# A change to a kernel

A Trainium2 kernel in raw Bass. Each change is traced through the code before it is run; then its result is given, and at the end why.

## The inputs

The reference program's inputs, by name, type and shape:

~~~text
L0_attn_x: float32 [4, 1024, 256]
L0_attn_Wq: float32 [256, 256]
L0_attn_Wk: float32 [256, 256]
L0_attn_Wv: float32 [256, 256]
L0_ffn_theta: float32 [256, 256]
L0_ffn_phi: float32 [256, 256]
L0_ffn_theta_noise: float32 [256, 256]
L0_ffn_phi_noise: float32 [256, 256]
L1_attn_w_qkv: float32 [3, 16, 16, 256]
L1_attn_w_o: float32 [256, 256]
L1_ffn_w1_w: float32 [1024, 256]
L1_ffn_w1_s: float32 [1024]
L1_ffn_w2_w: float32 [1024, 256]
L1_ffn_w2_s: float32 [1024]
L1_ffn_h1_w: float32 [1024, 1024]
L1_ffn_h1_s: float32 [1024]
L1_ffn_h2_w: float32 [1024, 1024]
L1_ffn_h2_s: float32 [1024]
L1_ffn_w3_w: float32 [256, 1024]
L1_ffn_w3_s: float32 [256]
~~~

## The kernel

This version passes the check below. Parts that the changes do not touch are left out, as marked.

~~~python
from contextlib import ExitStack
import concourse.bass as bass
import numpy as np
from concourse import mybir
B, S, D = 4, 1024, 256
HID = 1024
H, DK = 16, 16
P = 128
BANK = 512
KC = D // P
HC = HID // P
ST = S // P
HALF = 4
# ... lines 14 to 34 left out
G = 4
NST = 4
STEPS = [(c, j) for c in range(S // BANK) for j in range(4 * (c + 1))]
NS = len(STEPS)
LEAD = NS + 5
# ... lines 40 to 46 left out
GRP = 4
# ... lines 48 to 60 left out
    def wait_ge(self, sem, value):
        if value > self.met.get(sem.name, 0):
            self.met[sem.name] = value
            self.e.wait_ge(sem, value)
class Ring:
    def __init__(self, banks):
        self.banks, self.turn, self.holder, self.bank, self.before = list(banks), 0, {}, {}, {}
    def take(self, unit):
        b = self.banks[self.turn % len(self.banks)]
        self.turn += 1
# ... lines 71 to 79 stand in the diff
def order_first():
    out, outs = [], []
    pre = [[("stats1", b, h) for h in range(2)] for b in range(B)]
    out += [("stats1", 0, 0), ("stats1", 0, 1), ("weights1",), ("xload", 2), ("apply1", 0, 0), ("apply1", 0, 1),
            ("tr1", 0, 0, 0), ("tr1", 0, 0, 1), ("stats1", 1, 0), ("tr1", 0, 1, 0), ("tr1", 0, 1, 1)]
    def project(b):
        return ([("val1", b, t) for t in range(0, ST, 2)] + [("qk1", b, half, c) for half in range(2) for c in range(KC)])
    vals = project(0)[:ST // 2]
    out += vals[:1] + [("fold1", 0), ("fold1", 1)] + vals[1:] + project(0)[ST // 2:] + [("apply1", 1, 0)]
# ... lines 89 to 91 left out
    for b in range(B):
        side = [[] for _ in range(ST)]
        if b + 1 < B:
            n = b + 1
            p = project(n)
            side = [[("tr1", n, 0, 0), ("tr1", n, 0, 1), ("stats1", n, 1), p[4]], [p[5], ("apply1", n, 1)],
                    [("tr1", n, 1, 0), ("tr1", n, 1, 1)], [p[0]], [p[6]], [p[1], p[7]], [p[2]], [p[3]]]
        if b + 2 < B:
            side[ST - 2].append(("stats1", b + 2, 0))
            side[ST - 1].append(("apply1", b + 2, 0))
        for i in range(ST):
# ... lines 103 to 110 left out
            if n:
                out.append(("weigh1", pb, pi))
                if pi % HALF == HALF - 1:
                    outs += [("ostats1", pb, pi // HALF), None, ("oapply1", pb, pi // HALF)]
            if outs:
                if outs[0]:
                    out.append(outs[0])
                    if outs[0][0] == "oapply1":
                        out.append(("add1", *outs[0][1:]))
                outs = outs[1:]
            if trig:
                out.append(trig.pop(0))
                if not trig:
                    out += [("rload", loads.pop(0)), ("rload", loads.pop(0))]
            else:
                if rnd:
                    out.append(("weighed", rnd.pop(0)))
                    if loads:
                        out.append(("rload", loads.pop(0)))
    for n in rnd:
        out.append(("weighed", n))
        if loads:
            out.append(("rload", loads.pop(0)))
    out += [("rden1", B - 1, ST - 1), ("turn1", B - 1, ST - 1, 0), ("turn1", B - 1, ST - 1, 1), ("weigh1", B - 1, ST - 1)]
# ... lines 135 to 174 stand in the diff
                ("apply3", b, half, 1), ("tr3", b, half, 0), ("tr3", b, half, 1)]
    def proj(b, half):
        return [("qk3", b, half, m, c) for m in range(2) for c in range(KC)] + [("val3", b, half, t) for t in (0, 2)]
    follow = {"tr3": "trsplit3", "qk3": "qksplit3", "unturn3": "attn3", "otr3": "otrsplit3", "putmax3": "sendmax3"}
    first = {"tr3": "trlo3", "qk3": "qklo3"}
    out, late = [("weights3",)], []
    def run(units):
        for u in units:
# ... lines 183 to 192 left out
    def at(steps, units):
        for step, unit in zip(steps, units, strict=True):
# ... lines 195 to 202 left out
    for b in range(B):
        s0, end = b * G * NS, (b + 1) * G * NS
# ... lines 205 to 208 left out
        second = (7, 4, 5, 6, 8, 9, 10, 13, 14) if b + 1 < B else (7, 4, 6, 5, 7, 8, 9, 12, 13)
        at([end + n for n in (-4, -4, -2, -1, 0, 1, 2, 5, 6, *second)], post)
# ... lines 211 to 217 left out
    for s in range(-LEAD, total + 18):
        step = []
        steps.append(step)
        products, units, ahead = [], [], divmod(s + LEAD, NS) if s + LEAD < total else None
        for pair in range(2):
            if ahead:
                i, k0, width = MAXBLOCKS[ahead[1]]
                products += [("score3", *ahead, pair, side) for side in range(2)]
                units.append(("max3", *ahead, pair))
            if 0 <= s < total:
                products += [("st3", s, pair, side) for side in range(2)]
        if 0 <= s < total and STEPS[s % NS][1] * P >= STEPS[s % NS][0] * BANK:
            units.append(("mask3", s))
        if 0 <= s - 2 < total:
            units.append(("pv3", s - 2))
        finish, late = late, []
        for u in products + finish + units + plan.get(s, []):
            step.append(u)
            if u[0] in follow:
                late.append((follow[u[0]], *u[1:]))
            if u[0] == "oapply3" and u[3]:
                step.append(("add3", *u[1:3]))
# ... lines 240 to 244 left out
def order_third_and_fourth():
    out, steps = order_third()
    for s in range(-LEAD, SPLIT):
        out += steps.pop(0)
# ... lines 249 to 255 left out
    for k in range(LEAD):
        out += steps.pop(0)
        out += gates.pop(0) if k else [("tr4", 0, 0), ("trlo4", 0, 0), ("tr4", 0, 1), ("trlo4", 0, 1)]
    out += sum(gates, [])
    rest = steps
    def ahead(n):
        return [[("stats4", n)], [("apply4", n)],
                [("tr4", n, 0), ("trlo4", n, 0), ("tr4", n, 1), ("trlo4", n, 1)], []]
    side = ahead(1)
    for layer in range(2):
        for half in range(2):
            for c in range(HC):
                if rest:
                    units = rest.pop(0)
                    out += units + [("h2load",)] * (("pv3", STEPS3 - 1) in units)
# ... lines 271 to 274 left out
            out += side.pop(0)
    out += [u for oc in range(GRP) for u in (("silu4", 1, oc), ("gate4", 1, oc))]
    for n in range(1, 2 * B):
# ... lines 278 to 281 left out
        outs = [("ostats4", n - 1), ("oapply4", n - 1), ("add4", n - 1)]
# ... lines 283 to 285 left out
        side = [side[0], side[1] + outs[:1], side[2] + outs[1:], []]
        for layer in range(2):
            for half in range(2):
                out.append(("dense4", n, layer, half))
                out += side.pop(0)
# ... lines 291 to 293 left out
    return out + [("ostats4", 2 * B - 1), ("oapply4", 2 * B - 1), ("add4", 2 * B - 1), ("done4",)]
def sandwich(nc, x_in, wq0, wk0, wv0, theta, phi, theta_n, phi_n, wqkvT, woT, w1T, w2T, h1T, h2T,
             w3T, s1, s2, sh1, sh2, s3, out):
    ctx = ExitStack()
    with ctx:
        orders = {"first": order_first(), "second": order_second(), "fourth": order_third_and_fourth()}
        count, at, of_kind = {}, {}, {}
        for name in orders:
            for unit in orders[name]:
                group = GROUPS.get(unit[0], unit[0])
                count[group] = count.get(group, 0) + 1
                at[(name, "end") if unit == ("end",) else unit] = count[group]
                of_kind.setdefault(unit[0], []).append(unit)
        hands_back = {"tr1": "dve", "fold1": "dve", "qk1": "dve", "val1": "dve", "centre": "dve", "turn1": "dve", "weigh1": "act",
                      "tr2": "dve trlo2", "tile2": "act", "tr3": "act", "qk3": "act", "val3": "act",
                      "st3": "act", "putmax3": "dve sendmax3", "unturn3": "dve attn3", "otr3": "act", "wo3": "act",
                      "max3": "dve", "keep3": "dve", "tr4": "all", "tsilu4": "dve", "silu4": "act", "gate4": "dve", "dense4": "act", "last4": "dve"}
# ... lines 311 to 315 left out
        for unit in orders["second"]:
            if unit[0] in hands_back:
                ring2.take(unit)
        for unit in orders["fourth"]:
# ... lines 320 to 331 left out
            elif unit[0] in ("tr4", "tsilu4", "silu4", "gate4", "last4"):
# ... lines 333 to 335 left out
        last_st3 = {s: max((("st3", s, *head) for head in HEADS), key=at.get) for s in range(B * G * NS)}
        def stacked(g):
            return sem(f"stacked {g % NST}"), 16 * 12 * (g // NST + 1 + (g % NST == 0))
        splits = [u for u in orders["fourth"] if u[0] in ("tr3", "qk3", "otr3") and (u[0] == "otr3" or u[1])]
        split_of = {"tr3": "trsplit3", "qk3": "qksplit3", "otr3": "otrsplit3"}
# ... lines 341 to 344 left out
        def split_done(kind, b, *unit):
            return done("pool", split_of[kind], b, *unit) if b else done("dve", {"tr3": "trlo3", "qk3": "qklo3"}[kind], b, *unit)
# ... lines 347 to 351 left out
        def done(engine, *unit):
            return sem(f"{engine} {GROUPS.get(unit[0], unit[0])}"), at[unit]
        def nth(engine, kind, n):
            if n >= 0 and kind in GROUPS:
                return done(engine, *of_kind[kind][n])
            return sem(f"{engine} {GROUPS.get(kind, kind)}"), max(n + 1, 0)
        def mark(engine, kind):
            return sem(f"{engine} {GROUPS.get(kind, kind)}"), 1
        def back(ring, unit):
# ... lines 361 to 364 left out
            if before[0] in ("tr3", "qk3") and before[1] == 0:
                engine = {"tr3": "dve trlo3", "qk3": "dve qklo3"}[before[0]]
            if engine == "all":
                engine = "dve trlo4" if fast_form["now"] else "act tr4"
            if before[0] == "dense4":
                return sem("act dense4"), GRP * (at[before[:-1]] - 1) + before[-1] + 1
            engine, _, kind = engine.partition(" ")
            return done(engine, *((kind,) + before[1:] if kind else before))
        class Tally:
# ... lines 374 to 378 left out
            def last(self):
# ... lines 380 to 390 left out
        moments = {way: [sb(ctx, f"{name}_{way}", [P, HALF, *more]) for name, more in
                         (("stat", [6]), ("mv", [2]), ("var", []), ("rstd", []), ("term", []))] for way in ("in", "out")}
# ... lines 393 to 400 left out
        with ExitStack() as ph:
            y1 = sb(ph, "y1", [P, 2, HALF, D])
            flat_y = y1[:, :, :, :].rearrange("p h t d -> p (h t d)")
            xT1 = [[sb(ph, f"xT0_{i}{k}", [P, KC, S], f32r) for k in ("hi", "lo")] for i in range(2)]
            qT = [[sb(ph, f"qT{i}_{k}", [P, KC, S], f32r) for k in ("hi", "lo")] for i in range(2)]
            wm = [sb(ph, f"wm_{k}", [P, KC, D], f32r) for k in ("hi", "lo")]
# ... lines 407 to 416 left out
        with ExitStack() as ph:
            rstd2 = sb(ph, "rstd2", [P, 2 * B, HALF])
            y2 = sb(ph, "y2", [P, 2, HALF, D])
# ... lines 420 to 490 left out
        def perform(order, does):
            for unit in orders[order]:
                if unit[0] in does:
                    does[unit[0]](*unit[1:])
        def barrier(e, w, name, *own):
            for wait in own:
                w.wait_ge(*wait)
            e.drain().then_inc(sem("layers"), 1)
            w.wait_ge(sem("layers"), 5 * at[(name, "end")])
# ... lines 500 to 515 left out
        def tensor(e):
# ... lines 517 to 525 left out
            def tr1(b, h, c):
# ... lines 527 to 529 left out
                w.wait_ge(*done("dve", "apply1", b, h))
# ... lines 531 to 533 left out
                m.then_inc(*mark("pe", "tr1"))
# ... lines 535 to 541 left out
            def qk1(b, h, c):
# ... lines 543 to 545 left out
                w.wait_ge(*done("dve", "tr1", b, h, 1))
                cols = slice(h * BANK, (h + 1) * BANK)
                mm3(psum[:, ring1.bank[u], :],
                    [((wm[0][:, k, c * P:(c + 1) * P], wm[1][:, k, c * P:(c + 1) * P]),
                      (X[0][:, k, cols], X[1][:, k, cols])) for k in range(KC)]).then_inc(*mark("pe", "qk1"))
            def val1(b, t):
# ... lines 552 to 555 left out
                w.wait_ge(*done("dve", "tr1", b, 1, 1))
# ... lines 557 to 561 left out
            def scores1(b, i):
# ... lines 563 to 566 left out
                w.wait_ge(*done("dve", "qk1", b, 1, 1))
# ... lines 568 to 600 left out
            perform("first", {"centre": centre, "tr1": tr1, "fold1": fold1, "qk1": qk1, "val1": val1, "scores1": scores1, "turn1": turn1, "weigh1": weigh1,
                              "end": lambda: barrier(e, w, "first")})
            def tr2(n, c):
# ... lines 604 to 608 left out
                m.then_inc(*mark("pe", "tr2"))
            def tile2(n, t):
                u = ("tile2", n, t)
                T, tok = xT2[n % 2], slice(t * P, (t + 1) * P)
                w.wait_ge(*back(ring2, u))
                w.wait_ge(*done("dve", "trlo2", n, 1))
                mm3(psum[:, ring2.bank[u], :], [((T[0][:, c, tok], T[1][:, c, tok]), (trig[0][:, c, :], trig[1][:, c, :]))
                                                for c in range(KC)]).then_inc(*mark("pe", "tile2"))
            def verdict():
                w.wait_ge(*done("dve", "verdict"))
                e.matmul(psum[0:1, 0, 0:1], cnt[:, :], one[:, :], start=True, stop=True).then_inc(*mark("pe", "verdict"))
            perform("second", {"tr2": tr2, "tile2": tile2, "verdict": verdict, "end": lambda: barrier(e, w, "second")})
            def tr3(b, h, c):
# ... lines 622 to 629 left out
                m.then_inc(*mark("pe", "tr3"))
            def qk3(b, h, m, c):
                u = ("qk3", b, h, m, c)
                w.wait_ge(*done("dve", "weights3"))
                w.wait_ge(*back(ring3, u))
                w.wait_ge(*split_done("tr3", b, h, 1))
                o = m * D + c * P
                mm3(psum[:, ring3.bank[u], :], [((wa[0][:, k, o:o + P], wa[1][:, k, o:o + P]), (xT3[0][:, k, :], xT3[1][:, k, :]))
                                                for k in range(KC)]).then_inc(*mark("pe", "qk3"))
            def val3(b, h, t):
                u = ("val3", b, h, t)
                w.wait_ge(*back(ring3, u))
                w.wait_ge(*split_done("tr3", b, h, 1))
# ... lines 643 to 647 left out
            def begin3():
                w.wait_ge(*done("dve", "trlo3", 0, 1, 1))
# ... lines 650 to 706 left out
            def wo3(b, h, t):
                u = ("wo3", b, h, t)
                w.wait_ge(*back(ring3, u))
                w.wait_ge(*done("pool", "otrsplit3", b, h, t))
# ... lines 711 to 715 left out
            thirds = {"tr3": tr3, "qk3": qk3, "val3": val3, "begin3": begin3, "score3": score3, "putmax3": putmax3, "st3": st3,
                      "pv3": pv3, "unturn3": unturn3, "otr3": otr3, "wo3": wo3}
            def fourth(f):
                split = "dve trlo4" if f.fast else "act tr4"
                def ready4(*unit):
                    engine, _, kind = split.partition(" ")
                    return done(engine, kind, *unit)
                def tr4(n, c):
                    u = ("tr4", n, c)
# ... lines 725 to 728 left out
                    m.then_inc(*mark("pe", "tr4"))
                def gated(kind, name, n, oc):
                    u = (kind, n, oc)
                    w.wait_ge(sem(f"load {name}"), 16)
                    w.wait_ge(*back(ring4, u))
                    bank, cols, last = ring4.bank[u], slice(oc * P, (oc + 1) * P), (KC - 1, len(f.parts) - 1)
                    for c in range(KC):
                        w.wait_ge(*ready4(n, c))
                        for k, xT in enumerate(f.xT):
                            m = e.matmul(psum[:, bank, :], f.W[name][:, c, cols], xT[n % 2][:, c, :], start=(c, k) == (0, 0),
                                         stop=(c, k) == last)
                    m.then_inc(*mark("pe", kind))
                def hidden(i, n, layer, c):
                    kind = ("gate4", "dense4", "dense4")[layer]
                    if kind == "gate4":
# ... lines 744 to 746 left out
                    if f.fast:
                        return nth("dve", f"{kind} lo", nr)
                    return nth("dve", "gate4", nr) if kind == "gate4" else nth("act", "dense4", nr)
                def part4(n, layer, half, c):
                    i, name = (n + layer) % 2, ("h1", "h2")[layer]
                    w.wait_ge(sem(f"load {name}"), 16)
                    ocs, last = range(half * GRP, (half + 1) * GRP), (HC - 1, len(f.parts) - 1)
                    w.wait_ge(*hidden(i, n, layer, c))
                    for q, oc in enumerate(ocs):
# ... lines 756 to 758 left out
                        for k, h in enumerate(f.hid[i]):
                            m = e.matmul(psum[:, ring4.bank[u], :], f.W[name][:, c, oc * P:(oc + 1) * P], h[:, c, :],
                                         start=(c, k) == (0, 0), stop=(c, k) == last)
# ... lines 762 to 766 left out
                def last4(n, t):
                    u = ("last4", n, t)
                    i, tok, last = n % 2, slice(t * P, (t + 1) * P), (HC - 1, len(f.parts) - 1)
                    w.wait_ge(sem("load w3"), 16)
                    w.wait_ge(*back(ring4, u))
                    for c in range(HC):
                        w.wait_ge(*hidden(i, n, 2, c))
                        for k, h in enumerate(f.hid[i]):
                            m = e.matmul(psum[:, ring4.bank[u], 0:D], h[:, c, tok], f.W["w3"][:, c, :], start=(c, k) == (0, 0),
                                         stop=(c, k) == last)
                    m.then_inc(*mark("pe", "last4"))
                perform("fourth", {**thirds, "tr4": tr4, "silu4": lambda n, oc: gated("silu4", "w1", n, oc), "part4": part4,
# ... lines 779 to 781 left out
        def scalar(e):
# ... lines 783 to 788 left out
            def tr1(b, h, c):
                w.wait_ge(*done("pe", "tr1", b, h, c))
                if b > 1:
                    w.wait_ge(*done("pe", "scores1", b - 2, ST - 1))
                e.activation(xT1[b % 2][0][:, c, h * BANK:(h + 1) * BANK], psum[:, ring1.bank["tr1", b, h, c], :],
                             ACT.Copy).then_inc(*mark("act", "tr1"))
# ... lines 795 to 797 left out
            def qk1(b, h, c):
                w.wait_ge(*done("pe", "qk1", b, h, c))
                if b > 1:
                    w.wait_ge(*done("pe", "scores1", b - 2, ST - 1))
                e.activation(qT[b % 2][0][:, c, h * BANK:(h + 1) * BANK], psum[:, ring1.bank["qk1", b, h, c], :],
                             ACT.Copy).then_inc(*mark("act", "qk1"))
# ... lines 804 to 826 left out
            def weigh1(b, i):
# ... lines 828 to 830 left out
                if b:
                    w.wait_ge(*done("pool", "add1", b - 1, half))
# ... lines 833 to 849 left out
                             accum_out=changed[:, n:n + 1]).then_inc(*mark("act", "weighed"))
            perform("first", {"weights1": weights1, "tr1": tr1, "fold1": fold1, "qk1": qk1, "val1": val1, "exps1": exps1, "turn1": turn1,
                              "weigh1": weigh1, "sines": sines, "waves": waves, "weighed": weighed,
                              "end": lambda: barrier(e, w, "first")})
            def tr2(n, c):
                w.wait_ge(*done("pe", "tr2", n, c))
                if n > 1:
                    w.wait_ge(*done("pe", "tile2", n - 2, HALF - 1))
                e.activation(xT2[n % 2][0][:, c, :], psum[:, ring2.bank["tr2", n, c], :], ACT.Copy).then_inc(*mark("act", "tr2"))
# ... lines 859 to 871 stand in the diff
                def part(n):
                    w.wait_ge(*done("dve began", kind, n))
                    e.activation(var[:, :], mv[:, :, 1], ACT.Sqrt, bias=eps[:, :]).then_inc(*mark("act", kind))
                return part
            def stats2t():
                w.wait_ge(*done("dve began", "stats2t"))
                e.activation(moments["in"][2][:, :], moments["in"][1][:, :, 1], ACT.Sqrt,
# ... lines 879 to 885 stand in the diff
            perform("second", {"tr2": tr2, "tile2": tile2, "root2": root2, "stats2": std("in", "stats2"),
                               "ostats2": std("out", "ostats2"), "stats2t": stats2t, "oapply2": oapply2,
                               "end": lambda: barrier(e, w, "second")})
            def weights3():
                for name, hi, raw in (("wqkv", wa[0], raw_wa), ("wo", wo[0], raw_wo)):
                    w.wait_ge(sem(f"load {name}"), 16)
                    e.activation(hi[:, :, :], raw, ACT.Copy).then_inc(*mark("act", "weights3"))
            def tr3(b, h, c):
                bank = ring3.bank["tr3", b, h, c]
                w.wait_ge(*done("pe", "tr3", b, h, c))
                if b:
                    dst, free = raw_of(("tr3", b, h, c))
# ... lines 898 to 902 left out
                e.activation(dst, psum[:, bank, :], ACT.Copy).then_inc(*mark("act", "tr3"))
            def qk3(b, h, m, c):
                w.wait_ge(*done("pe", "qk3", b, h, m, c))
                if b:
                    dst, free = raw_of(("qk3", b, h, m, c))
# ... lines 908 to 910 left out
                e.activation(dst, psum[:, ring3.bank["qk3", b, h, m, c], :], ACT.Copy).then_inc(*mark("act", "qk3"))
# ... lines 912 to 952 left out
            thirds = {"weights3": weights3, "tr3": tr3, "qk3": qk3, "val3": val3, "stack3": stack3,
                      "putmax3": putmax3, "st3": st3, "otr3": otr3, "wo3": wo3}
            def fourth(f):
# ... lines 956 to 962 left out
                def tr4(n, c):
                    w.wait_ge(*done("pe", "tr4", n, c))
                    if n == 1:
                        w.wait_ge(*done("pool", "add3", B - 1, 1))
                    if n > 1:
                        w.wait_ge(*done("pe", "gate4", n - 2, HC - 1))
                    e.activation(f.xT[0][n % 2][:, c, :], psum[:, ring4.bank["tr4", n, c], :], ACT.Copy).then_inc(*mark("act", "tr4"))
# ... lines 970 to 1009 left out
                perform("fourth", {**thirds, "tr4": tr4, "tsilu4": tsilu4, "silu4": silu4, "gate4": lambda n, oc: n and split4(n, oc),
# ... lines 1011 to 1013 left out
        for unit in orders["fourth"]:
            if unit[0] == "gate4":
                raw_turns.append(("gate4 lo", unit[1] * HC + unit[2]))
            elif unit[0] == "dense4":
                raw_turns += [("dense4 lo", (2 * unit[1] + unit[2]) * HC + unit[3] * GRP + q) for q in range(GRP)]
# ... lines 1019 to 1031 left out
        def vector(e):
            w, own = Waits(e), Tally("dve own")
            def moments_of(way, src, tiles=range(HALF)):
                stat, mv = moments[way][:2]
# ... lines 1036 to 1042 left out
                    if t < HALF - 1:
                        m.then_inc(*own.up())
                return m
            def guess(way, kind):
                _, mv, var, rstd, term = moments[way]
                w.wait_ge(*own.last())
                e.tensor_scalar(var[:, :], mv[:, :, 1], EPS, None, ALU.add).then_inc(*own.up())
                w.wait_ge(*own.last())
                e.tensor_scalar(term[:, :].bitcast(i32), var[:, :].bitcast(i32), 1, None, ALU.logical_shift_right).then_inc(*own.up())
# ... lines 1052 to 1060 stand in the diff
            def normalise(way, src, dst, tiles=range(HALF)):
                _, mv, _, rstd, _ = moments[way]
                for t in tiles:
                    m = e.tensor_scalar(dst(t), src(t), mv[:, t, 0:1], rstd[:, t:t + 1], ALU.subtract, ALU.mult)
                return m
            def low(kind, dst, src, hi):
                return e.tensor_tensor(dst, src, plain(hi), ALU.subtract).then_inc(*mark("dve", kind))
            def x_tiles(b, h):
                t0 = b * ST + HALF * h
                return lambda t: x[:, t0 + t, :]
            def stats1(b, h):
                way = "out" if (b, h) == (0, 1) else "in"
                w.wait_ge(sem(f"half {2 * b + h}"), 16)
                if (b, h) == (1, 0):
                    w.wait_ge(*done("dve", "apply1", 0, 0))
                elif (b, h) > (1, 0):
                    w.wait_ge(*done("dve", "apply1", *((b, 0) if h else (b - 1, 1))))
                moments_of(way, x_tiles(b, h)).then_inc(*own.up())
                guess(way, "stats1")
            def apply1(b, h):
                apart = (b, h) == (0, 1)
                way, dst = ("out", spare1) if apart else ("in", shared)
                w.wait_ge(*done("pool", "stats1", b, h))
                if not apart and b:
                    w.wait_ge(*done("pe", "tr1", *((b, 0) if h else (b - 1, 1) if b > 1 else (0, 0)), 1))
                normalise(way, x_tiles(b, h), lambda t: dst[:, t, :]).then_inc(*mark("dve", "apply1"))
# ... lines 1087 to 1092 left out
            def tr1(b, h, c):
                w.wait_ge(*done("act", "tr1", b, h, c))
                cols = slice(h * BANK, (h + 1) * BANK)
                low("tr1", xT1[b % 2][1][:, c, cols], psum[:, ring1.bank["tr1", b, h, c], :], xT1[b % 2][0][:, c, cols])
# ... lines 1097 to 1099 left out
            def qk1(b, h, c):
                w.wait_ge(*done("act", "qk1", b, h, c))
                cols, T = slice(h * BANK, (h + 1) * BANK), qT[b % 2]
                low("qk1", T[1][:, c, cols], psum[:, ring1.bank["qk1", b, h, c], :], T[0][:, c, cols])
# ... lines 1104 to 1108 left out
            def scores1(b, i):
# ... lines 1110 to 1115 left out
                w.wait_ge(*own.last())
                e.tensor_scalar(nb[:, k:k + 1], mx[:, k:k + 1], -SC0, None, ALU.mult).then_inc(*mark("dve", "scores1"))
            def rden1(b, i):
# ... lines 1119 to 1122 left out
                e.reciprocal(rden[:, k:k + 1], den[:, k:k + 1]).then_inc(*mark("dve", "rden1"))
# ... lines 1124 to 1128 left out
            def ostats1(b, h):
                w.wait_ge(*done("act", "weigh1", b, HALF * h + HALF - 1))
                w.wait_ge(*(done("dve", "oapply1", *((b, 0) if h else (b - 1, 1))) if (b, h) != (0, 0) else done("dve", "apply1", 0, 1)))
# ... lines 1132 to 1136 left out
            def trig_part(n, k):
                ang = angles[n]
                quarter, shift = (0.25, float(np.pi / 2)) if n == 0 else (0.0, 0.0)
                w.wait_ge(sem("load trig"), 32 * (n + 1))
                if k == 0:
                    e.tensor_tensor(ang, ang, noise, ALU.add).then_inc(*own.up())
                    w.wait_ge(*own.last())
                    e.tensor_scalar(turns, ang, 1 / TWO_PI, quarter, ALU.mult, ALU.add).then_inc(*own.up())
                    w.wait_ge(*own.last())
                    m = e.tensor_scalar(turns, turns, ROUND, None, ALU.add)
                elif k == 1:
                    w.wait_ge(*done("dve", "trig", n, 0))
                    e.tensor_scalar(turns, turns, -ROUND, None, ALU.add).then_inc(*own.up())
                    w.wait_ge(*own.last())
                    e.scalar_tensor_tensor(ang, turns, -C1, ang, ALU.mult, ALU.add).then_inc(*own.up())
                    w.wait_ge(*own.last())
                    m = e.scalar_tensor_tensor(ang, turns, -C2, ang, ALU.mult, ALU.add)
                else:
                    w.wait_ge(*done("dve", "trig", n, 1))
                    e.scalar_tensor_tensor(ang, turns, -C3, ang, ALU.mult, ALU.add).then_inc(*own.up())
                    w.wait_ge(*own.last())
                    e.tensor_scalar(ang, ang, shift, PI_BELOW, ALU.add, ALU.min).then_inc(*own.up())
                    w.wait_ge(*own.last())
                    m = e.tensor_scalar(ang, ang, -PI_BELOW, None, ALU.max)
                m.then_inc(*mark("dve", "trig"))
            def centre():
                w.wait_ge(*done("pe", "centre"))
                for n, ang in enumerate(angles):
                    a = ang.rearrange("p (c d) -> p c d", c=KC)
                    shift = psum[:, ring1.bank["centre",], n * D:(n + 1) * D].unsqueeze(1).to_broadcast([P, KC, D])
                    m = e.tensor_tensor(a, a, shift, ALU.add)
                m.then_inc(*mark("dve", "centre"))
            def waves():
                for n, ang in enumerate(angles):
                    w.wait_ge(*nth("act", "waves", n))
                    m = e.tensor_tensor(trig[1][:, :, n * D:(n + 1) * D], ang.rearrange("p (c d) -> p c d", c=KC),
                                        plain(trig[0][:, :, n * D:(n + 1) * D]), ALU.subtract)
                m.then_inc(*mark("dve", "waves"))
            perform("first", {"stats1": stats1, "apply1": apply1, "centre": centre, "weights1": weights1,
                              "tr1": tr1, "fold1": fold1, "qk1": qk1, "val1": val1, "scores1": scores1, "rden1": rden1, "turn1": turn1,
                              "ostats1": ostats1, "oapply1": oapply1, "trig": trig_part, "waves": waves, "end": lambda: barrier(e, w, "first")})
# ... lines 1178 to 1194 stand in the diff
                low("trlo2", xT2[n % 2][1][:, c, :], psum[:, ring2.bank["tr2", n, c], :], xT2[n % 2][0][:, c, :])
            def power2(n, t):
                w.wait_ge(*done("act", "tile2", n, t))
                if n > 1:
                    w.wait_ge(*done("act", "root2", n - 2))
                e.tensor_tensor(pw[:, n % 2, t, :], sq[:, t % 2, 0:D], sq[:, t % 2, D:2 * D], ALU.add).then_inc(*mark("dve", "power2"))
            def ostats2(n):
                w.wait_ge(*done("act", "root2", n))
# ... lines 1203 to 1216 stand in the diff
                    w.wait_ge(*nth("act", "weights3", n))
                    e.tensor_tensor(parts[1][:, :, :], raw, plain(parts[0][:, :, :]), ALU.subtract).then_inc(*own.up())
                e.memset(later[:, 0:BANK - P], 0.0).then_inc(*own.up())
                e.tensor_copy(later[:, BANK - P:], tri16[:, :]).then_inc(*own.up())
                w.wait_ge(*own.last())
                e.nop().then_inc(*mark("dve", "weights3"))
            def source3(b, h):
                return ("out", xr[:, :, :]) if (b, h) == (0, 1) else ("in", shared)
            def begin_stats3(b, h):
                way, buf = source3(b, h)
# ... lines 1227 to 1229 left out
                moments_of(way, lambda t: buf[:, t, :], range(2))
            def stats3(b, h):
                way, buf = source3(b, h)
                moments_of(way, lambda t: buf[:, t, :], range(2, 4)).then_inc(*own.up())
                guess(way, "stats3")
            def apply3(b, h, part):
                way, buf = source3(b, h)
                w.wait_ge(*done("pool", "stats3", b, h))
                normalise(way, lambda t: buf[:, t, :], lambda t: buf[:, t, :],
                          range(2 * part, 2 * part + 2)).then_inc(*mark("dve", "apply3"))
            def trlo3(b, h, c):
                w.wait_ge(*done("act", "tr3", b, h, c))
                low("trlo3", xT3[1][:, c, :], psum[:, ring3.bank["tr3", b, h, c], :], xT3[0][:, c, :])
            def qklo3(b, h, m, c):
                w.wait_ge(*done("act", "qk3", b, h, m, c))
                cols = slice(h * BANK, (h + 1) * BANK)
                low("qklo3", nat[m][1][:, c, cols], psum[:, ring3.bank["qk3", b, h, m, c], :], nat[m][0][:, c, cols])
            def max3(g, n, pair):
# ... lines 1248 to 1252 left out
                else:
                    w.wait_ge(*done("dve", "weights3"))
                    w.wait_ge(*nth("dve", "max3", at["max3", g, n, pair] - 3))
                    for side in range(2):
                        w.wait_ge(*done("pe", "score3", g, n, pair, side))
                        m = e.tensor_tensor_reduce(masked[:, 2 * pair + side, 0:width], psum[:, bank + side, 0:width], later[:, BANK - width:], 1.0,
                                                   LEAST, ALU.add, ALU.max, mxs[:, g % 2, k0 // BANK, side, pair, i:i + 1])
# ... lines 1260 to 1274 left out
            def attn3(g, c):
# ... lines 1276 to 1279 left out
                e.reciprocal(rd, src[:, :, :, DK]).then_inc(*own.up())
                w.wait_ge(*own.last())
                if b:
                    w.wait_ge(*nth("pool", "add3", 2 * (b - 1) + c))
# ... lines 1284 to 1311 left out
            thirds = {"weights3": weights3, "begin stats3": begin_stats3, "stats3": stats3, "apply3": apply3, "trlo3": trlo3,
# ... lines 1313 to 1315 left out
            def fourth(f):
# ... lines 1317 to 1322 left out
                def apply4(n):
                    w.wait_ge(*done("pool", "stats4", n))
                    w.wait_ge(*done("pe", "tr4", n - 1, 1))
                    normalise("in", lambda t: f.xa[n % NXA][:, t, :], lambda t: shared[:, t, :]).then_inc(*mark("dve", "apply4"))
                def trlo4(n, c):
                    if f.fast:
                        w.wait_ge(*done("act", "tr4", n, c))
                        low("trlo4", f.xT[1][n % 2][:, c, :], psum[:, ring4.bank["tr4", n, c], :], f.xT[0][n % 2][:, c, :])
                def scales4():
                    w.wait_ge(sem("load scales"), 16 * 5)
                    e.tensor_scalar(f.sc["s1/2"][:, :], f.sc["s1"][:, :], 0.5, None, ALU.mult).then_inc(*own.up())
                    w.wait_ge(*own.last())
                    e.tensor_tensor(f.sc["s2 s1/2"][:, :], f.sc["s1/2"][:, :], f.sc["s2"][:, :], ALU.mult).then_inc(*mark("dve", "scales4"))
                def tsilu4(n, oc):
                    t, bank = f.sil[:, oc % 2, :], ring4.bank["tsilu4", n, oc]
                    w.wait_ge(*done("act", "tsilu4", n, oc))
                    e.scalar_tensor_tensor(t, t, 1.0, psum[:, bank, :], ALU.add, ALU.mult).then_inc(*mark("dve", "tsilu4"))
# ... lines 1340 to 1355 left out
                def split4(n, oc):
                    if f.fast:
                        k, H = raw_turns.index(("gate4 lo", n * HC + oc)) % 2, f.hid[n % 2]
                        w.wait_ge(*done("act", "gate4", n, oc))
                        low("gate4 lo", H[1][:, oc, :], f.raw[:, k, :], H[0][:, oc, :])
                def dense4(n, layer, half):
                    if not f.fast:
                        return
                    for q in range(GRP):
# ... lines 1365 to 1368 left out
                        low("dense4 lo", H[1][:, oc, :], f.raw[:, k, :], H[0][:, oc, :])
                def last4(n, t):
                    w.wait_ge(*done("pe", "last4", n, t))
                    if n:
                        w.wait_ge(*done("pool", "add4", n - 1))
# ... lines 1374 to 1383 left out
                perform("fourth", {**thirds, "scales4": scales4, "tsilu4": tsilu4, "split4": split4, "stats4": stats4, "apply4": apply4, "trlo4": trlo4, "gate4": gate4, "dense4": dense4, "last4": last4,
# ... lines 1385 to 1390 left out
        def gpsimd(e):
# ... lines 1392 to 1400 left out
            def newton(way, kind, ready):
                _, _, var, rstd, term = moments[way]
                w.wait_ge(*ready)
                for n in range(3):
                    e.tensor_tensor(term[:, :], rstd[:, :], rstd[:, :], ALU.mult).then_inc(*own.up())
                    w.wait_ge(*own.last())
                    e.tensor_tensor(term[:, :], term[:, :], var[:, :], ALU.mult).then_inc(*own.up())
                    w.wait_ge(*own.last())
                    e.tensor_scalar(term[:, :], term[:, :], -0.5, 1.5, ALU.mult, ALU.add).then_inc(*own.up())
                    w.wait_ge(*own.last())
                    m = e.tensor_tensor(rstd[:, :], rstd[:, :], term[:, :], ALU.mult)
                    if n < 2:
                        m.then_inc(*own.up())
                        w.wait_ge(*own.last())
                m.then_inc(*mark("pool", kind))
            def add(kind, dst, y, *ready):
                for r in ready:
                    w.wait_ge(*r)
                e.tensor_tensor(dst, dst, y, ALU.add).then_inc(*mark("pool", kind))
            def add1(b, h):
                t0 = b * ST + HALF * h
                add("add1", x[:, t0:t0 + HALF, :], y1[:, h, :, :], done("dve", "oapply1", b, h))
# ... lines 1423 to 1431 stand in the diff
                    e.memset(t, value).then_inc(*mark("pool", "const3"))
            def stats3(b, h):
                newton("out" if (b, h) == (0, 1) else "in", "stats3", done("dve", "stats3", b, h))
            def ostats3(b, h):
                newton("out", "ostats3", done("dve", "ostats3", b, h))
            def split(kind, hi, lo, raw, ready):
                w.wait_ge(*ready)
                e.tensor_copy(hi, raw).then_inc(*own.up())
                w.wait_ge(*own.last())
                e.tensor_tensor(lo, raw, plain(hi), ALU.subtract).then_inc(*mark("pool", kind))
            def trsplit3(b, h, c):
                w.wait_ge(*done("pe", "val3", *((b, 0) if h else (b - 1, 1)), 2))
                split("trsplit3", xT3[0][:, c, :], xT3[1][:, c, :], raw_of(("tr3", b, h, c))[0], done("act", "tr3", b, h, c))
            def qksplit3(b, h, m, c):
# ... lines 1446 to 1448 left out
                split("qksplit3", nat[m][0][:, c, cols], nat[m][1][:, c, cols], raw_of(("qk3", b, h, m, c))[0],
                      done("act", "qk3", b, h, m, c))
            def otrsplit3(b, h, t):
                w.wait_ge(*nth("pe", "wo3", at["wo3", b, h, t] - 2))
                split("otrsplit3", aT[0][:, :, :].rearrange("p c t -> p (c t)"), aT[1][:, :, :].rearrange("p c t -> p (c t)"),
# ... lines 1454 to 1467 left out
            def add3(b, h):
                add("add3", xr[:, :, :], y3[:, h, :, :], done("dve", "oapply3", b, h, 1), (sem("load xr"), 16 * (2 * b + h + 2)))
            thirds = {"weights3": weights3, "stats3": stats3, "ostats3": ostats3, "mask3": mask3, "trsplit3": trsplit3,
                      "qksplit3": qksplit3, "otrsplit3": otrsplit3, "sendmax3": sendmax3, "add3": add3,
                      "stats3t": lambda: newton("in", "stats3t", done("dve", "stats3t"))}
            def fourth(f):
                def add4(n):
                    add("add4", f.xa[n % NXA][:, :, :], f.y[:, :, :], done("dve", "oapply4", n),
                        (sem(f"load xa{n % NXA}"), 16 * (n // NXA + 1)))
                perform("fourth", {**thirds, **(weight_loads(e, w, f) if f.fast else {}), "stats4": lambda n: newton("in", "stats4", done("dve", "stats4", n)),
                                   "ostats4": lambda n: newton("out", "ostats4", done("dve", "ostats4", n)), "add4": add4})
            flag_branch(e, w, [own], fourth)
        def sync(e):
# ... lines 1481 to 1488 left out
            def trigload(n):
                w.wait_ge(*done("pe", "tr1", 0, 1, 1))
# ... lines 1491 to 1496 left out
                w.wait_ge(*done("dve", "waves"))
                if n > 1:
                    w.wait_ge(*done("act", "weighed", n - 2))
                e.dma_start(pieces1[n % 2].rearrange("p (c n) -> p c n", c=chunks),
                            rows(weights[name])[:, c:c + chunks, :]).then_inc(sem(f"rload {n % 2}"), 16)
            def xloads(n):
                for k in range(n, 2 * B):
                    xload(k)
# ... lines 1505 to 1511 stand in the diff
                e.dma_start(shared, half_of(xs, 0, 0)).then_inc(sem("load shared2"), 16)
            perform("second", {"add2": add2, "load2t": load2t,
                               "end": lambda: barrier(e, w, "second", *[(sem(f"half {n}"), 32) for n in range(2 * B)])})
            def weights3():
                e.dma_start(raw_wa, rows(wqkvT)).then_inc(sem("load wqkv"), 16)
                e.dma_start(raw_wo, rows(woT)).then_inc(sem("load wo"), 16)
            def load3(b, h):
                if (b, h) == (0, 1):
                    e.dma_start(xr[:, :, :], half_of(xs, b, h)).then_inc(sem("load xr"), 16)
                elif (b, h) != (0, 0):
                    w.wait_ge(*done("pe", "tr3", *((b, 0) if h else (b - 1, 1) if b > 1 else (0, 0)), 1))
                    e.dma_start(shared, half_of(xs, b, h)).then_inc(sem("load shared3"), 16)
            def stack3(g, half):
                w.wait_ge(*split_done("qk3", g // G, 1 if half is None else half, 1, 1))
# ... lines 1526 to 1532 left out
            def oload3(b, h):
                if (b, h) == (0, 0):
                    w.wait_ge(*done("pe", "tr3", 0, 1, 1))
# ... lines 1536 to 1538 left out
            def add3(b, h):
                w.wait_ge(*done("pool", "add3", b, h))
                e.dma_start(half_of(xs, b, h), xr[:, :, :]).then_inc(sem(f"half {2 * b + h}"), 16)
            def load3t():
                w.wait_ge(sem("half 0"), 48)
                w.wait_ge(*done("pe", "tr3", B - 1, 1, 1))
                e.dma_start(shared, half_of(xs, 0, 0)).then_inc(sem("load shared3"), 16)
            thirds = {"weights3": weights3, "load3": load3, "stack3": stack3, "oload3": oload3, "add3": add3, "load3t": load3t}
            def fourth(f):
# ... lines 1548 to 1562 left out
                def add4(n):
                    w.wait_ge(*done("pool", "add4", n))
# ... lines 1565 to 1568 left out
                perform("fourth", {**thirds, **({} if f.fast else weight_loads(e, w, f)), "xload4": xload4, "add4": add4, "done4": done4, "wload4": wload4})
# ... lines 1570 to 1576 left out
def kernel(**inputs):
# ... lines 1578 to 1593 left out
    for name, v in laid.items():
        v = np.ascontiguousarray(v)
        arrays[f"in_{name}"] = v
        args.append(nc.dram_tensor(f"in_{name}", v.shape, mybir.dt.from_np(v.dtype), kind="ExternalInput").ap())
    args.append(nc.dram_tensor("out_x", (B, S, D), f32, kind="ExternalOutput").ap())
# ... lines 1599 to 1601 left out
~~~

## The check

Each version is built for the chip and then run in the instruction-level simulator with its race detector on. The run must end, and the outputs must be finite and agree with the reference within bounds. A version can fail by a data race, a semaphore race, a deadlock, NaN or inf, wrong values, a read of memory that it has not written, or a refusal by the build. The simulator fills memory that was never written with NaN and refuses most reads of bytes that still belong to an earlier tile. The race detector takes semaphore waits and drains, with what follows from them, as order. Queue order serves between TensorE's matmuls and transposes, except in the row-tile case below; on another engine it does not order a compute instruction's write after an earlier compute instruction's read, whatever the distance. It also counts as data races, when nothing orders them, two engines on one PSUM bank and 32-partition quadrant, reads included; two matmuls from different row tiles of one tiling mode into one bank and quadrant; and two Pool instructions in which different Q7 cores both read or both write the same 16 partitions, the cores being counted from each operand's start partition. A wait on an engine's compute instruction covers its earlier compute instructions. Most reads of SBUF or PSUM bytes last written under another tensor's name are refused, padding included.

## Change 1, to the kernel above

~~~diff
--- before.py
+++ after.py
@@ -71,9 +71,9 @@
         self.bank[unit], self.before[unit], self.holder[b] = b, self.holder.get(b), unit
 GROUPS = {kind: group for group, kinds in (
     ("moments", "stats1 ostats1 stats3 ostats3 stats3t stats4 ostats4"),
-    ("moments2", "stats2 stats2t ostats2"),
+    ("moments2", "stats2 stats2t ostats2"), ("inverse2", "inv2 oinv2 tinv2"),
     ("applied", "apply1 oapply1 apply2t apply3 oapply3 apply3t apply4 oapply4"),
-    ("added", "add1 add2 add3 add4"), ("tr", "tr1 tr2 tr3 tr4"), ("tr lo", "trlo2 trlo3 trlo4"), ("split", "trsplit3 qksplit3 otrsplit3"), ("qk", "qk1 qk3"),
+    ("added", "add1 add3 add4"), ("tr", "tr1 tr2 tr3 tr4"), ("tr lo", "trlo2 trlo3 trlo4"), ("split", "trsplit3 qksplit3 otrsplit3"), ("qk", "qk1 qk3"),
     ("val", "val1 val3")) for kind in kinds.split()}
 PIECES = [(name, c, n) for name, chunks, n in (("w1", KC, 1), ("w2", KC, 1), ("h1", HC, 1), ("h2", HC, 1), ("w3", HC, HC // 2))
           for c in range(0, chunks, n)]
@@ -135,40 +135,26 @@
     outs += [("ostats1", B - 1, 1), ("oapply1", B - 1, 1), ("add1", B - 1, 1)]
     return out + [u for u in outs if u] + [("end",)]
 def order_second():
-    out, outs, late = [], [], []
-    def settle():
-        for u in late:
-            out.append(u)
-            if u[0] == "power2" and u[2] == HALF - 1:
-                out.append(("root2", u[1]))
-                outs.extend([("ostats2", u[1]), ("oapply2", u[1])])
-        late.clear()
+    out = []
     def tr(n, c):
-        out.append(("tr2", n, c))
-        late.append(("trlo2", n, c))
-    tr(0, 0)
-    settle()
-    tr(0, 1)
-    settle()
-    out += [("stats2", 0), ("stats2", 1)]
+        return [("tr2", n, c), ("trlo2", n, c)] if n < 2 * B else []
+    def quarter(t, ready, last):
+        units = [[("stats2", ready)], [("inv2", ready)], [], []][t] if ready < 2 * B else []
+        if last >= 0:
+            units = [[("root2", last)], [("ostats2", last)], [("oinv2", last)], [("oapply2", last), ("add2", last)]][t] + units
+        return units
+    out += tr(0, 0) + tr(0, 1) + [("stats2", 0), ("inv2", 0), ("stats2", 1), ("inv2", 1)]
     for n in range(2 * B):
         for t in range(HALF):
-            out.append(("tile2", n, t))
-            late.append(("power2", n, t))
-            if t == 1 and n + 2 < 2 * B:
-                out.append(("stats2", n + 2))
-            if t in (0, 2) and outs:
-                out.append(outs.pop(0))
-                if out[-1][0] == "oapply2":
-                    out.append(("add2", out[-1][1]))
-            settle()
+            out += [("tile2", n, t)] + [("trlo2", n + 1, t - 1)] * (t in (1, 2) and n + 1 < 2 * B) + [("power2", n, t)]
+            out += quarter(t, n + 2, n - 1)
             if t < 2 and n + 1 < 2 * B:
-                tr(n + 1, t)
-            if n == 2 * B - 1 and t in (0, 1, 3):
-                out.append((("load2t", "stats2t", None, "apply2t")[t],))
-    settle()
-    out += outs + [("add2", 2 * B - 1)]
-    return out + [("verdict",), ("end",)]
+                out.append(("tr2", n + 1, t))
+            if n == 2 * B - 1 and t != 1:
+                out.append((("load2t", None, "stats2t", "tinv2")[t],))
+    for t in range(HALF):
+        out += quarter(t, 2 * B, 2 * B - 1)
+    return out + [("apply2t",), ("verdict",), ("end",)]
 def order_third():
     def pre(b, half):
         return [("load3", b, half), ("begin stats3", b, half), ("stats3", b, half), ("apply3", b, half, 0),
@@ -859,13 +845,13 @@
             def tile2(n, t):
                 w.wait_ge(*done("pe", "tile2", n, t))
                 w.wait_ge(*nth("dve", "power2", n * HALF + t - 2))
-                w.wait_ge(*done("dve", "stats2", n))
+                w.wait_ge(*done("dve", "inv2", n))
                 e.activation(sq[:, t % 2, :], psum[:, ring2.bank["tile2", n, t], :], ACT.Square,
                              scale=rstd2[:, n, t:t + 1]).then_inc(*mark("act", "tile2"))
             def root2(n):
                 w.wait_ge(*done("dve", "power2", n, HALF - 1))
                 if n > 1:
-                    w.wait_ge(*done("pool", "add2", n - 2))
+                    w.wait_ge(*done("dve", "add2", n - 2))
                 e.activation(y2[:, n % 2, :, :], pw[:, n % 2, :, :], ACT.Sqrt).then_inc(*mark("act", "root2"))
             def std(way, kind):
                 mv, var = moments[way][1:3]
@@ -879,7 +865,7 @@
                              bias=eps[:, :]).then_inc(*mark("act", "stats2t"))
             def oapply2(n):
                 rstd, term = moments["out"][3:]
-                w.wait_ge(*done("dve", "ostats2", n))
+                w.wait_ge(*done("dve", "oinv2", n))
                 for t in range(HALF):
                     m = e.activation(y2[:, n % 2, t, :], y2[:, n % 2, t, :], ACT.Identity, bias=term[:, t:t + 1], scale=rstd[:, t:t + 1])
                 m.then_inc(*mark("act", "oapply2"))
@@ -1052,9 +1038,9 @@
                 w.wait_ge(*own.last())
                 e.tensor_scalar(rstd[:, :].bitcast(i32), term[:, :].bitcast(i32), -1.0, RSQRT_GUESS, ALU.mult,
                                 ALU.add).then_inc(*mark("dve", kind))
-            def inverse(way, kind, *key):
+            def inverse(way, rooted, kind, *key):
                 _, mv, var, rstd, term = moments[way]
-                w.wait_ge(*done("act", kind, *key))
+                w.wait_ge(*done("act", rooted, *key))
                 e.reciprocal(rstd[:, :], var[:, :]).then_inc(*own.up())
                 w.wait_ge(*own.last())
                 e.scalar_tensor_tensor(term[:, :], mv[:, :, 0], -1.0, rstd[:, :], ALU.mult, ALU.mult).then_inc(*mark("dve", kind))
@@ -1178,17 +1164,19 @@
             def half_tiles(n):
                 return lambda t: x[:, n * HALF + t, :]
             def stats2(n):
-                w.wait_ge(*done("dve", "stats2", n - 1) if n else done("dve", "apply1", B - 1, 1))
+                w.wait_ge(*done("dve", "inv2", n - 1) if n else done("dve", "apply1", B - 1, 1))
                 moments_of("in", half_tiles(n)).then_inc(*mark("dve began", "stats2"))
+            def inv2(n):
                 w.wait_ge(*done("act", "stats2", n))
-                e.reciprocal(rstd2[:, n, :], moments["in"][2][:, :]).then_inc(*mark("dve", "stats2"))
+                e.reciprocal(rstd2[:, n, :], moments["in"][2][:, :]).then_inc(*mark("dve", "inv2"))
             def stats2t():
                 w.wait_ge(sem("load shared2"), 16)
-                w.wait_ge(*done("dve", "stats2", 2 * B - 1))
+                w.wait_ge(*done("dve", "inv2", 2 * B - 1))
                 moments_of("in", lambda t: shared[:, t, :]).then_inc(*mark("dve began", "stats2t"))
-                inverse("in", "stats2t")
+            def tinv2():
+                inverse("in", "stats2t", "tinv2")
             def apply2t():
-                w.wait_ge(*done("dve", "stats2t"))
+                w.wait_ge(*done("dve", "tinv2"))
                 normalise("in", lambda t: shared[:, t, :], lambda t: shared[:, t, :]).then_inc(*mark("dve", "apply2t"))
             def trlo2(n, c):
                 w.wait_ge(*done("act", "tr2", n, c))
@@ -1203,14 +1191,19 @@
                 if n:
                     w.wait_ge(*done("act", "oapply2", n - 1))
                 moments_of("out", lambda t: y2[:, n % 2, t, :]).then_inc(*mark("dve began", "ostats2"))
-                inverse("out", "ostats2", n)
+            def oinv2(n):
+                inverse("out", "ostats2", "oinv2", n)
+            def add2(n):
+                w.wait_ge(*done("act", "oapply2", n))
+                rows_ = x[:, n * HALF:(n + 1) * HALF, :]
+                e.tensor_tensor(rows_, rows_, y2[:, n % 2, :, :], ALU.add).then_inc(*mark("dve", "add2"))
             def verdict():
                 w.wait_ge(*done("act", "weighed", len(PIECES) - 1))
                 e.tensor_reduce(cnt[:, :], changed[:, :], AX.X, ALU.add).then_inc(*mark("dve", "verdict"))
                 w.wait_ge(*done("pe", "verdict"))
                 e.tensor_scalar(flag[:, :], psum[0:1, 0, 0:1], 0.0, None, ALU.is_gt).then_inc(*mark("dve", "flag"))
-            perform("second", {"stats2": stats2, "stats2t": stats2t, "apply2t": apply2t, "trlo2": trlo2,
-                               "power2": power2, "ostats2": ostats2,
+            perform("second", {"stats2": stats2, "inv2": inv2, "stats2t": stats2t, "tinv2": tinv2, "apply2t": apply2t, "trlo2": trlo2,
+                               "power2": power2, "ostats2": ostats2, "oinv2": oinv2, "add2": add2,
                                "verdict": verdict, "end": lambda: barrier(e, w, "second")})
             def weights3():
                 for n, (parts, raw) in enumerate(((wa, raw_wa), (wo, raw_wo))):
@@ -1423,9 +1416,7 @@
             perform("first", {"stats1": lambda b, h: newton("out" if (b, h) == (0, 1) else "in", "stats1", done("dve", "stats1", b, h)),
                               "ostats1": lambda b, h: newton("out", "ostats1", done("dve", "ostats1", b, h)), "add1": add1,
                               "end": lambda: barrier(e, w, "first")})
-            def add2(n):
-                add("add2", x[:, n * HALF:(n + 1) * HALF, :], y2[:, n % 2, :, :], done("act", "oapply2", n))
-            perform("second", {"add2": add2, "end": lambda: barrier(e, w, "second")})
+            perform("second", {"end": lambda: barrier(e, w, "second")})
             def weights3():
                 for t, value in ((Ks[0][:, :, :].bitcast(f32), 1.0), (va[0][:, :, :], 1.0), (va[1][:, :, :], 1.0),
                                  (Ks[1][:, :, :].bitcast(f32), 1.0), (Ks[2][:, :, :].bitcast(f32), 1.0), (Ks[3][:, :, :].bitcast(f32), 1.0)):
@@ -1505,7 +1496,7 @@
             perform("first", {"weights1": weights1, "xload": xloads, "trigload": trigload,
                               "rload": rload, "end": lambda: barrier(e, w, "first")})
             def add2(n):
-                w.wait_ge(*done("pool", "add2", n))
+                w.wait_ge(*done("dve", "add2", n))
                 e.dma_start(half_of(xs, *divmod(n, 2)), x[:, n * HALF:(n + 1) * HALF, :]).then_inc(sem(f"half {n}"), 16)
             def load2t():
                 w.wait_ge(sem("half 0"), 32)
~~~

### Trace

1. Hunks in order.
 - `GROUPS` gains group `inverse2` (inv2, oinv2, tinv2), and `add2` leaves `added`.
 - `order_second` is rewritten with `tr` and `quarter`; the calls for inv2, oinv2 and tinv2 become units of their own.
 - ACT `tile2` waits on `inv2`, `root2` on `dve add2`, and `oapply2` on `oinv2`.
 - `inverse` takes `rooted` beside `kind`.
 - DVE `stats2`, `stats2t` and `ostats2` are split; DVE gains `add2` (x, y2).
 - Pool loses `add2`; sync `add2` waits on the DVE.

2. The order, run by hand.
 - Preamble: tr2 00, trlo2 00, tr2 01, trlo2 01, stats2 0, inv2 0, stats2 1, inv2 1.
 - n=0: tile2 00, power2 00, stats2 2, tr2 10; tile2 01, trlo2 10, power2 01, inv2 2, tr2 11; tile2 02, trlo2 11, power2 02; tile2 03, power2 03.
 - n=1, t=0: tile2 10, power2 10, root2 0, stats2 3, tr2 20. t=1: tile2 11, trlo2 20, power2 11, ostats2 0, inv2 3, tr2 21. t=2: tile2 12, trlo2 21, power2 12, oinv2 0. t=3: tile2 13, power2 13, oapply2 0, add2 0.
 - n=7: root2 6 and load2t; ostats2 6; oinv2 6 and stats2t; oapply2 6, add2 6 and tinv2. The tail is root2 7, ostats2 7, oinv2 7, oapply2 7, add2 7, apply2t, verdict, end.
 - Every half appears once in each kind, since `ready` runs 2..7 after the preamble's 0 and 1, and `last` runs 0..7.

3. Semaphore counts: does any group now promise more increments than are issued? `dve inverse2` is raised by `mark("dve", "inv2")` and by `inverse` with `kind` "oinv2" or "tinv2", once per unit, in list order. `dve began moments2` and `act moments2` still rise once per stats2, ostats2 and stats2t, in one order on both engines; stats2t stands between ostats2 6 and ostats2 7 for both. `added` counts add1, add3 and add4, and Pool issues just those. `dve add2` is its own semaphore, raised to 8. The counts agree.

4. Moments "in": can stats2 n+1 overwrite mv or var early? `stats2` begins with `w.wait_ge(*done("dve", "inv2", n - 1) ...)`, and inv2 waits `done("act", "stats2", n)`. So the ACT read of mv and the DVE read of var are both complete before the next moments are written. stats2t waits inv2 7, and tinv2 waits the ACT stats2t. The reciprocal reads var under the same allocation, written by the ACT just before. apply2t waits tinv2 and finds mv and rstd intact, since only "out" units lie between.

5. Moments "out": ostats2 n waits `done("act", "oapply2", n - 1)`, so the old rstd and term have been read. oinv2 waits the ACT ostats2, which waits `dve began`, so its mv is complete too. ACT oapply2 waits oinv2 n, hence sees both rstd and term. Separating the two halves leaves no gap, because no other second-phase unit uses "out" between them.

6. x: DVE add2 n now writes x rows that stats2 n (DVE) and tr2 n (PE) read. DVE queue order would not order that write after the read. The chain is add2 ← `done("act", "oapply2", n)` ← oinv2 ← ACT ostats2 ← DVE ostats2 ← root2 ← power2(n,3) ← ACT tile2(n,3), which waits `done("dve", "inv2", n)` and PE tile2. inv2 n follows the stats2 n read through the ACT; PE tile2 n follows trlo2(n,1) ← ACT tr2 ← PE tr2. Both reads are ordered. Add1's writes lie before the barrier of "first". The store to `xs` waits `done("dve", "add2", n)`.

7. y2[n % 2]: root2 2 writes slot 0, which add2 0 read; `w.wait_ge(*done("dve", "add2", n - 2))` covers it. oapply2's in-place write follows ostats2's DVE read through oinv2. For pw, power2 n waits root2 n-2, at iteration n-1. For sq, tile2(n,t) waits power2 number 4n+t-2, so two slots suffice.

8. Does the later trlo2 break a bank or xT2? The next holder of a tr2 bank waits `dve trlo2`, and trlo2 waits ACT tr2, so the two reads of the bank are ordered. PE tile2(n+1,0) waits trlo2(n+1,1), placed at t=2 of iteration n. ACT tr2 n waits PE tile2(n-2,3) before writing xT2, and trlo2 follows it. The count of ring2 banks is in lines left out. Even with one bank, tile2 01 would wait trlo2 10, behind only power2 00 and stats2 2 on DVE, neither of which needs tile2 01.

9. Deadlock in a middle trip, n=3. ACT: tile2 30, root2 2, stats2 5, tr2 40, tile2 31, ostats2 2, tr2 41, tile2 32, tile2 33, oapply2 2. DVE: power2 30, stats2 5, trlo2 40, power2 31, ostats2 2, inv2 5, trlo2 41, power2 32, oinv2 2, power2 33, add2 2. ACT stats2 5 needs DVE stats2 5, which needs inv2 4 from n=2. trlo2 41 needs ACT tr2 41, after ACT ostats2 2, whose `began` precedes trlo2 41 on DVE. oapply2 2 needs oinv2 2, and oinv2 2 does not need tile2 33. root2 2 needs power2 23 and add2 0, both earlier. No cycle.

10. Sync: add2 0..5 precede load2t, whose `half 0` ≥ 32 needs only the store of add2 0; stats2t comes later on DVE and nothing sync needs before it depends on it. At the tail, PE verdict follows DVE verdict, which queues behind power2 73, hence after the ACT tile2 reads; bank 0 is free.

11. Pool now holds only the barrier in "second": it drains and raises `layers` from 5 to 6 directly after its first barrier. Could that fill someone's wait ≥ 5? It comes after Pool saw all five first increments, so no wait at 5 is met falsely; wait ≥ 10 still needs all five second increments.

12. Legality of the new DVE add: fp32 SBUF operands x `[P,4,256]`, y2 `[P,4,256]`, output exactly over its first input, all from partition 0. The Trainium skill's VectorE page asks that two SBUF inputs start in one quadrant, which holds. Semaphores grow by one name (`dve add2`); `dve inverse2` takes the place of `dve moments2`. The total lies in lines left out.

13. Nothing found fails. The riskiest new access is the DVE write of x in add2 over rows DVE and PE read earlier; `w.wait_ge(*done("act", "oapply2", n))` closes it through the chain of step 6. The arithmetic is unchanged. The forecast is a pass.

Verdict before the run: it passes the check (chance of passing: 90 in 100).

### Result

The version passed the check. It also gave the right result on a Trainium2 chip.

## Why change 1 passed

A near version deadlocked:

~~~text
DeadlockException: Deadlock detected!
simulate(): machine quiescent with 26 timeline(s) still parked — deadlock:
  core 0 I-17314: parked on SemWait { wait: SyncWait { sync_type: semaphore, id: 189, ant_name: Some("dve_began_moments2"), wait_mode: sem_ge_imm, wait_value: Some(17), wait_reg: None }, receive_overhead_ns: 8 }
  core 0 I-1759: parked on SemWait { wait: SyncWait { sync_type: semaphore, id: 125, ant_name: Some("dve_verdict"), wait_mode: sem_ge_imm, wait_value: Some(1), wait_reg: None }, receive_overhead_ns: 29 }
[cut]
~~~

From that version to this one:

~~~diff
--- before.py
+++ after.py
@@ -72,5 +72,5 @@
 GROUPS = {kind: group for group, kinds in (
     ("moments", "stats1 ostats1 stats3 ostats3 stats3t stats4 ostats4"),
-    ("moments2", "stats2 stats2t ostats2"), ("inverse2", "inv2 oinv2"),
+    ("moments2", "stats2 stats2t ostats2"), ("inverse2", "inv2 oinv2 tinv2"),
     ("applied", "apply1 oapply1 apply2t apply3 oapply3 apply3t apply4 oapply4"),
     ("added", "add1 add3 add4"), ("tr", "tr1 tr2 tr3 tr4"), ("tr lo", "trlo2 trlo3 trlo4"), ("split", "trsplit3 qksplit3 otrsplit3"), ("qk", "qk1 qk3"),
@@ -151,9 +151,9 @@
             if t < 2 and n + 1 < 2 * B:
                 out.append(("tr2", n + 1, t))
-            if n == 2 * B - 1 and t in (0, 1, 3):
-                out.append((("load2t", "stats2t", None, "apply2t")[t],))
+            if n == 2 * B - 1 and t != 1:
+                out.append((("load2t", None, "stats2t", "tinv2")[t],))
     for t in range(HALF):
         out += quarter(t, 2 * B, 2 * B - 1)
-    return out + [("verdict",), ("end",)]
+    return out + [("apply2t",), ("verdict",), ("end",)]
 def order_third():
     def pre(b, half):
@@ -1174,7 +1174,8 @@
                 w.wait_ge(*done("dve", "inv2", 2 * B - 1))
                 moments_of("in", lambda t: shared[:, t, :]).then_inc(*mark("dve began", "stats2t"))
-                inverse("in", "stats2t", "stats2t")
+            def tinv2():
+                inverse("in", "stats2t", "tinv2")
             def apply2t():
-                w.wait_ge(*done("dve", "stats2t"))
+                w.wait_ge(*done("dve", "tinv2"))
                 normalise("in", lambda t: shared[:, t, :], lambda t: shared[:, t, :]).then_inc(*mark("dve", "apply2t"))
             def trlo2(n, c):
@@ -1202,5 +1203,5 @@
                 w.wait_ge(*done("pe", "verdict"))
                 e.tensor_scalar(flag[:, :], psum[0:1, 0, 0:1], 0.0, None, ALU.is_gt).then_inc(*mark("dve", "flag"))
-            perform("second", {"stats2": stats2, "inv2": inv2, "stats2t": stats2t, "apply2t": apply2t, "trlo2": trlo2,
+            perform("second", {"stats2": stats2, "inv2": inv2, "stats2t": stats2t, "tinv2": tinv2, "apply2t": apply2t, "trlo2": trlo2,
                                "power2": power2, "ostats2": ostats2, "oinv2": oinv2, "add2": add2,
                                "verdict": verdict, "end": lambda: barrier(e, w, "second")})
~~~

The easiest place to break is the numbering of grouped semaphores. By the code, `done` names the semaphore by group (`GROUPS.get(unit[0], unit[0])`) and takes the value `at[unit]`, which counts every unit of the group; so each unit up to the one awaited must raise that engine's semaphore.

Here `("inverse2", "inv2 oinv2 tinv2")` groups just the units that raise `dve inverse2`. Before `tinv2` come 8 `inv2` and 7 `oinv2` (0 to 6), so it is number 16 and its own increment makes 16. `w.wait_ge(*done("dve", "tinv2"))` in `apply2t` is met.

The near version kept `inverse("in", "stats2t", "stats2t")`, which raises `dve moments2`, while its `inv2` and `oinv2` raised `dve inverse2`. In `moments2`, `stats2t` is number 8 + 7 + 1 = 16, but `dve moments2` rose once. `apply2t` waited for 16 with 1, and stood on the Vector queue ahead of `("ostats2", 7)`.

That unit's `dve began moments2` value is 17, exactly the value I-17314 is parked on; I-1759 waits for `dve_verdict`, later on the same queue. The Vector engine's own park is cut from the message, but the code fixes its place. The ScalarE wait for 17 comes after its `oapply2` 6 and its `root2` 7, which needs `power2` (7, 3); after that `power2` only `add2` 6, whose wait is then met, and `apply2t` stand before `("ostats2", 7)` on the Vector queue.

The trace in hindsight. The forecast was right. Step 3 decided it: it matched the increments of `inverse2` and `dve began moments2` to the units in list order, the kind of count that the near version failed on `dve moments2`, though it did not write out the 16 and 17. Step 9 adds that the middle trip has no wait cycle; step 10 checks only `load2t` and the verdict at the tail. Step 8 rests on a ring2 bank count in left-out lines and covers one bank instead; step 6 takes the read of x by `tr2` from a body left out; step 12 leaves the semaphore total open. The pass settles the build doubt in step 12, and the simulator's race check settles the order on x; the chip run gave the right result.

To carry over. When a change moves an increment to another grouped semaphore, recount for every wait on either group: the awaited unit's number in its group must equal the increments that engine really issues up to that unit.
